# A change to a kernel

A Trainium2 kernel in raw Bass. Each change is traced through the code before it is run; then its result is given, and at the end why.

## The inputs

From the reference program:

~~~python
kernel_name = 'mk_adj_resnorm_d2_adj_r2_a6fed8'
_drawn_inputs = setup_inputs
def setup_inputs(seed: int=0):
    np.random.seed(seed)
    _w = jnp.asarray
    def _rec_inputs():
        import jax
        import jax.numpy as jnp
        _gk = jax.random.key(seed)
        x = -0.0005207 + 1.001 * jax.random.normal(jax.random.fold_in(_gk, 1), (4096, 128), jnp.float32)
        _a = jax.random.bernoulli(jax.random.fold_in(_gk, 2), 0.000976562, (4096, 4096))
        _a = jnp.logical_or(_a, jnp.swapaxes(_a, -1, -2))
        _a = jnp.logical_or(_a, jnp.eye(4096, dtype=bool))
        adj = _a.astype(jnp.int32)
        return (x, adj)
    x, adj = _rec_inputs()
    def _L0_gnn_setup():
        import jax, jax.numpy as jnp
        import numpy as np
        N = 4096
        D_IN = 128
        D_HID = 128
        D_OUT = 128
        key = jax.random.key(seed)
        k_x, k_a, k_q, k_k, k_v = jax.random.split(key, 5)
        X = jax.random.normal(k_x, (N, D_IN), dtype=jnp.float32)
        A = jax.random.randint(k_a, (N, N), 0, 2, dtype=jnp.int32)
        A = A * (1 - jnp.eye(N, dtype=jnp.int32))
        Wq = jax.random.normal(k_q, (D_IN, D_HID), dtype=jnp.float32) / 10.0
        Wk = jax.random.normal(k_k, (D_IN, D_HID), dtype=jnp.float32) / 10.0
        Wv = jax.random.normal(k_v, (D_IN, D_OUT), dtype=jnp.float32) / 10.0
        return {'X': X, 'A': A, 'Wq': Wq, 'Wk': Wk, 'Wv': Wv}
    _L0_gnn_all = _L0_gnn_setup()
    _L0_gnn_in = {k: v for k, v in _L0_gnn_all.items() if k in ('Wq', 'Wk', 'Wv')}
    del _L0_gnn_all
    def _L1_gnn_setup():
        import jax, jax.numpy as jnp
        import numpy as np
        N = 4096
        D_IN = 128
        D_OUT = 128
        NEG_INF = -9000000000000000.0
        key = jax.random.key(seed)
        k1, k2, k3, k4 = jax.random.split(key, 4)
        node_features = jax.random.normal(k1, (N, D_IN), dtype=jnp.float32)
        adjacency_matrix = jax.random.randint(k2, (N, N), 0, 2, dtype=jnp.int32)
        W = jax.random.normal(k3, (D_OUT, D_IN), dtype=jnp.float32) / np.sqrt(D_IN)
        b_W = jnp.zeros((D_OUT,), dtype=jnp.float32)
        a_vec = jax.random.normal(k4, (2 * D_OUT,), dtype=jnp.float32) / np.sqrt(2 * D_OUT)
        b_a = jnp.zeros((1,), dtype=jnp.float32)
        return {'node_features': node_features, 'adjacency_matrix': adjacency_matrix, 'W': W, 'b_W': b_W, 'a_vec': a_vec, 'b_a': b_a}
    _L1_gnn_all = _L1_gnn_setup()
    _L1_gnn_in = {k: v for k, v in _L1_gnn_all.items() if k in ('W', 'b_W', 'a_vec', 'b_a')}
    del _L1_gnn_all
    return {'x': x, 'adj': adj, 'L0_gnn_Wq': _L0_gnn_in['Wq'], 'L0_gnn_Wk': _L0_gnn_in['Wk'], 'L0_gnn_Wv': _L0_gnn_in['Wv'], 'L1_gnn_W': _L1_gnn_in['W'], 'L1_gnn_b_W': _L1_gnn_in['b_W'], 'L1_gnn_a_vec': _L1_gnn_in['a_vec'], 'L1_gnn_b_a': _L1_gnn_in['b_a']}
def setup_inputs(seed=0):
    import zlib
    import numpy as np
    out = dict(_drawn_inputs(seed))
    spreads = {'L1_gnn_b_W': (0.0, 0.1)}
    factors = {}
    for name, (base, spread) in spreads.items():
        noise = np.random.default_rng([zlib.crc32(name.encode()), seed]).standard_normal(out[name].shape)
        drawn = base * np.exp(spread * noise) if base else spread * noise
        out[name] = jnp.asarray(drawn.astype(out[name].dtype))
    for name, factor in factors.items():
        out[name] = (out[name] * factor).astype(out[name].dtype)
    return out
~~~

## The kernel

This version passes the check below. Parts that the changes do not touch are left out, as marked.

~~~python
from contextlib import ExitStack
import numpy as np
import concourse.bass as bass
from concourse import mybir
F32 = mybir.dt.float32
F16 = mybir.dt.float16
F8 = mybir.dt.float8e4
I32 = mybir.dt.int32
ALU = mybir.AluOpType
ACT = mybir.ActivationFunctionType
AX = mybir.AxisListType.X
P = 128
EPS = 1e-5
SLOPE = 0.2
MAX_EXP = 13.5
MAX_F = 1.7
V_SCALE = 1024.0
FLT_MAX = float(np.finfo(np.float32).max)
NEG = 9e15
CODE_SCALE, CODE_BIAS = 255.0, -254.0
BELOW = 1 - 2.0 ** -11
def graph_layers(nc, x, adj, Wq, Wk, Wv, W, b, a_vec, b_a, out, force_general=False):
    N, D = x.shape
    assert D == P and N == 4096
    T = N // P
    Q = 4
    QUADS = T // Q
    G = 4
    TG = T // G
    GW = TG * P
    HW = GW // 2
    U = 16
    S = G * U
    CW = 1024
    PW = 512
    CHUNKS = N // CW
    PARTS = 4
    LOADS = PARTS * CHUNKS * G
    SLOTS = 8
    NA = 3
    NE = 8
    CODES_AHEAD = 4
    EXPS_AT = (1, 2, 3, 4, 6, 8)
    HALVED = 3
    FIRST = QUADS - 4
    W2_AT, W2_KEPT_AT = (5, 8), (8, 11)
    SPREAD_AT, R_AT = (11, 13), (12, 14)
    ACC_AT, PROJECT_AT, FIN_AT, SQUARE_AT, VARY_AT = 4, 5, 8, 10, 12
    NEXT_HALF = 3
    U_READY, CENTRE_READY, BB_READY, M0_READY, CS_READY = 3, 5, 7, 8, 9
    DEN_READY, ROWS_READY, W2_READY = 10, 12, 13
    DIAG_AT = 40
# ... lines 53 to 62 left out
    with ExitStack() as ctx:
        def sb(name, shape, dt=F32):
            return ctx.enter_context(nc.sbuf_tensor(name, shape, dt))
        def sem(name):
            return ctx.enter_context(nc.semaphore(name))
        banks = ctx.enter_context(nc.psum_tensor("banks", [P, 8, 512], F32))
        bank = [banks[:, i, :] for i in range(8)]
        def wide(i):
            return banks[:, i:i + 2, :].rearrange("p b c -> p (b c)")
        def quad(i):
            return banks[:, i:i + 2, :].rearrange("p b (h c) -> p (b h) c", h=2)
        ps_acc = [[bank[0], bank[1]], [bank[2], bank[3]]]
        ps_y0 = [quad(0), quad(2)] + [quad(2)] * (QUADS - 2)
        ps_xt = [bank[7], bank[4], bank[6]] + [bank[7]] * (QUADS - 3)
        ps_at = [bank[4 + i][:, :].bitcast(F16) for i in range(NA)]
        ps_code = [bank[4 + i][:, :].bitcast(F8).rearrange("p (n b) -> p n b", b=2) for i in range(NA)]
        ps_row = bank[7]
        ps_row2 = bank[6]
        ps_exp = [bank[4 + i][:, 256:256 + 2 * Q].rearrange("p (k q) -> p k q", k=2) for i in range(2)]
        ps_u = bank[5]
        ps_m0 = bank[6]
        ps_cs = bank[3]
        ps_w2 = bank[7]
        ident = sb("ident", [P, P])
        ident16 = sb("ident16", [P, P], F16)
        ones = sb("ones", [P, P])
# ... lines 89 to 104 left out
        e_half = e_sb[:, :, :].rearrange("p k n -> p (k n)").bitcast(F16).rearrange(
            "p (k n h) -> p k n h", k=NE, h=2)
# ... lines 107 to 112 left out
        R = sb("R", [P, 2, GW])
        x_tr = sb("x_tr", [P, 4, Q * P])
        acc_t = sb("acc_t", [P, GW])
# ... lines 116 to 182 left out
        r_ready = sem("r_ready")
# ... lines 184 to 189 left out
        mm_done = sem("mm_done")
        acc_copied = sem("acc_copied")
        half_done = sem("half_done")
        fin_mm = sem("fin_mm")
        rden_ready = sem("rden_ready")
        y_ready = sem("y_ready")
# ... lines 196 to 205 left out
        def wait_xhat(eng, i):
            if i < 2:
                eng.wait_ge(xhat_ready, i + 1)
            else:
                eng.wait_ge(xhat_later, i - 1)
        def group_at(slot, offset):
            g, rest = divmod(slot - offset, U)
            return g - 1 if rest == 0 and 1 <= g < G else None
        def quad_tiles(i):
            return slice(Q * i, Q * (i + 1))
        QW = Q * P
# ... lines 217 to 246 left out
        KEPT = [4 * QUADS, 7 * QUADS]
        SCORED = [16, 10]
        VARIED = [25, 19]
        ROWS = [26, 20]
        def if_general(eng):
            eng.wait_ge(verdict, 14)
            return eng.If(eng.value_load(flag[0:1, 0:1]) != 0)
        def tensor_general(pe):
            made = [0]
            def product(ins):
                made[0] += 1
                ins.then_inc(g_made, 1)
                pe.wait_ge(g_kept, made[0])
            def turned(src):
                for i in range(QUADS):
                    for q in range(Q):
                        ins = nc.tensor.transpose(bank[0][:, q * P:(q + 1) * P], src[:, Q * i + q, :],
                                                  ident[:, :])
                    product(ins)
            def by_rows(w):
                for i in range(QUADS):
                    product(nc.tensor.matmul(bank[0][:, :], w[:, :], xhat_t[:, i * QW:(i + 1) * QW],
                                             start=True, stop=True))
            def by_cols(w, bias_row):
                for i in range(QUADS):
                    for q in range(Q):
                        t = Q * i + q
                        dst = bank[0][:, q * P:(q + 1) * P]
                        ins = nc.tensor.matmul(dst, xhat_t[:, t * P:(t + 1) * P], w[:, :], start=True,
                                               stop=bias_row is None)
                        if bias_row is not None:
                            ins = nc.tensor.matmul(dst, ones[0:1, :], bias_row[:, :], start=False, stop=True)
                    product(ins)
# ... lines 280 to 318 left out
                def keep(dst):
                    kept[0] += 1
                    act.wait_ge(g_made, kept[0])
                    nc.scalar.copy(dst, bank[0][:, :]).then_inc(g_kept, 1)
                def keep_all(dst):
                    for i in range(QUADS):
                        keep(dst(i))
                def cols(buf):
                    return lambda i: buf[:, i * QW:(i + 1) * QW]
                def by_tile(buf):
                    return lambda i: buf[:, Q * i:Q * (i + 1), :].rearrange("p q d -> p (q d)")
# ... lines 330 to 352 left out
        def sync_general(sp):
            with if_general(sp):
                for q in range(2):
                    sp.wait_ge(stored[q], 16 * G)
                sp.dma_start(wq, Wq).then_inc(g_loaded, 16)
                sp.dma_start(wk, Wk).then_inc(g_loaded, 16)
                sp.dma_start(x_sb[:, :, :], x_nat).then_inc(g_loaded, 16)
                sp.dma_start(w_t, W.rearrange("o d -> d o"), allow_slow_non_contiguous=True).then_inc(g_loaded, 16)
                sp.wait_ge(g_loaded, 64)
            for q in range(2):
                sp.wait_ge(stored[q], 16 * G)
        def gpsimd_general(pool):
            with if_general(pool):
                for n in range(2):
                    with pool.Fori(0, T) as t:
                        pool.wait_ge(g_vec[n], ROWS[n] * t + VARIED[n])
                        nc.gpsimd.tensor_tensor(frstd[:, 0, 0:1], frv[:, 0:1], minus_half[:, :],
                                                ALU.pow).then_inc(g_rstd[n], 1)
        def vector_general(dve):
            with if_general(dve):
# ... lines 373 to 376 left out
                        def step(ins):
                            done[0] += 1
                            ins.then_inc(g_vec[n], 1)
                            dve.wait_ge(g_vec[n], ROWS[n] * t + done[0])
# ... lines 381 to 430 left out
                nc.vector.tensor_scalar(s_col[:, :], bank[1][:, 0:T], cs[:, 0:1], None,
                                        ALU.add).then_inc(g_small, 1)
                dve.wait_ge(g_small, 2)
                tiles(1)
        with nc.Block() as block:
            @block.sync
            def _(sp):
                def load_x(i):
                    sp.dma_start(x_sb[:, quad_tiles(i), :], x_t[:, i, :, :]).then_inc(x_loaded[i], 16)
                def load(m):
                    n, part = divmod(m, PARTS)
                    g, c = divmod(n, CHUNKS)
                    k, h = divmod(part, 2)
                    col = c * CW + k * PW
                    if m >= SLOTS:
                        sp.wait_ge(codes_ready, m - SLOTS + 1)
                    sp.dma_start(a_parts[:, m % SLOTS, :, :],
                                 adj_t[:, 2 * g + h, :, col:col + PW]).then_inc(a_loaded[m % SLOTS], 16)
                def store(g, q):
                    if 2 * g + q < 2 * G - 1:
                        sp.wait_ge(out_ready, 2 * g + q + 1)
                    else:
                        sp.wait_ge(out_scaled, 2)
                    sp.dma_start(out_t[:, 2 * g + q, :, :], out_sb[:, quad_tiles(q), :]).then_inc(stored[q], 16)
                load_x(0)
                sp.dma_start(acol[:, :], a_cols, allow_slow_non_contiguous=True).then_inc(avec_loaded, 16)
                load_x(1)
                load(0)
                load_x(2)
                load(1)
                load_x(3)
                load(2)
                load(3)
                for i in range(4, QUADS):
# ... lines 465 to 479 left out
            def _(pool):
# ... lines 481 to 499 left out
                def biases():
                    pool.wait_ge(norm_ready, 1)
                    nc.gpsimd.tensor_scalar(bias[:, 2:3], norm_u[:, :], D ** 0.5, cs[:, 0:1],
                                            ALU.mult, ALU.add).then_inc(bias_ready, 1)
                    nc.gpsimd.tensor_scalar(bias[:, 0:1], norm_u[:, :], (1 - SLOPE) * D ** 0.5, None,
                                            ALU.mult).then_inc(bias_ready, 1)
                    nc.gpsimd.tensor_scalar(bias[:, 1:2], norm_u[:, :], -0.5 * D ** 0.5, float(np.log(V_SCALE)),
                                            ALU.mult, ALU.add).then_inc(bias_ready, 1)
                    pool.wait_ge(bias_ready, 1)
                    nc.gpsimd.tensor_scalar(bias[:, 3:4], bias[:, 2:3], 1 - SLOPE, None,
                                            ALU.mult).then_inc(bias_ready, 1)
                def root(i):
                    if i >= 2:
                        wait_xhat(pool, i - 2)
                        pool.wait_ge(aggr_ready, i - 1)
                        pool.wait_ge(rstd_ready, i - 1)
                        nc.gpsimd.tensor_scalar(rv[:, i % 2, :], mean_var[:, i % 2, :, 1], EPS, None,
                                                ALU.add).then_inc(rv_ready, 1)
                    pool.wait_ge(rv_ready, i + 1)
                    nc.gpsimd.tensor_tensor(rstd[:, i % 2, :], rv[:, i % 2, :],
                                            minus_half[:, :].broadcast_to([P, Q]), ALU.pow).then_inc(rstd_ready, 1)
                def divide(i):
                    pool.wait_ge(rstd_ready, i + 1)
                    nc.gpsimd.tensor_tensor(xhat_st[:, quad_tiles(i), :], xhat_st[:, quad_tiles(i), :],
                                            rstd[:, i % 2, :].unsqueeze(2).broadcast_to([P, Q, D + 2]),
                                            ALU.mult).then_inc(xhat_later, 1)
                def words(i):
                    ts = quad_tiles(i)
                    pool.wait_ge(exps_ready, 3 * i + 3)
                    nc.gpsimd.tensor_scalar(cr_half[:, :, ts, 1], cr_exp[:, :, ts], BELOW, None,
                                            ALU.mult).then_inc(words_ready, 1)
                    pool.wait_ge(words_ready, 2 * i + 1)
                    nc.gpsimd.tensor_tensor(cr_half[:, :, ts, 0], cr_exp[:, :, ts], cr_half[:, :, ts, 1],
                                            ALU.subtract).then_inc(words_ready, 1)
                def features(i, half=None):
                    ts, rs = quad_tiles(i), slice(0, Q)
                    made, kept = feat_ready, parts_ready
                    if half is not None:
                        ts, rs = slice(Q // 2 * half, Q // 2 * (half + 1)), slice(Q // 2 * half, Q // 2 * (half + 1))
                    if half == 0:
                        made, kept = feat_half, parts_half
                    f = feat[:, i % 2, rs, :]
                    n = rs.stop - rs.start
                    pool.wait_ge(exps_ready, 3 * i + 1)
                    wait_xhat(pool, i)
                    if i >= 2:
                        pool.wait_ge(parts_ready, 2 * (i - 1))
                    nc.gpsimd.tensor_tensor(f[:, :, 0:D - 1], xhat[:, ts, 0:D - 1],
                                            v_exp[:, ts].unsqueeze(2).broadcast_to([P, n, D - 1]),
                                            ALU.mult).then_inc(made, 1)
                    nc.gpsimd.tensor_copy(f[:, :, D - 1], v_exp[:, ts]).then_inc(made, 1)
                    pool.wait_ge(made, 2 * i + 2)
                    nc.gpsimd.tensor_copy(fh[:, ts, :], f).then_inc(kept, 1)
                    pool.wait_ge(kept, 2 * i + 1)
                    nc.gpsimd.tensor_tensor(fl[:, ts, :], f, fh[:, ts, :], ALU.subtract).then_inc(kept, 1)
# ... lines 555 to 568 left out
                        pool.wait_ge(stored[q], 16 * g)
                    nc.gpsimd.tensor_tensor(out_sb[:, quad_tiles(q), :], y[:, quad_tiles(q), :],
                                            frstd[:, q, :].unsqueeze(2).broadcast_to([P, Q, D]),
                                            ALU.mult).then_inc(out_ready, 1)
                biases()
                root(0)
                root(1)
                features(0, 0)
                features(0, 1)
                features(1)
                for i in (2, 3):
                    root(i)
                    divide(i)
                words(2)
# ... lines 583 to 603 left out
            def _(act):
# ... lines 605 to 608 left out
                act.dma_start(brow[:, :], b_row).then_inc(biases_loaded, 16)
                def copy_xt(i):
                    act.wait_ge(xt_ready, i + 1)
                    if i >= 4:
                        act.wait_ge(y0_ready, i - 3)
                    nc.scalar.copy(x_tr[:, i % 4, :], ps_xt[i][:, :]).then_inc(xt_copied, 1)
                def keep(i):
                    act.wait_ge(y0_ready, i + 1)
                    nc.scalar.copy(xhat_st[:, quad_tiles(i), :], ps_y0[i][:, :, 0:D + 2]).then_inc(y0_kept, 1)
                def exps(i):
                    ts = quad_tiles(i)
                    if i < 2:
                        act.wait_ge(cols_ready, i + 1)
                        act.wait_ge(bias_ready, 4)
                        act.wait_ge(at_half, i + 1)
                        exp_c, exp_r = ps_exp[i][:, 0, :], ps_exp[i][:, 1, :]
                    else:
                        wait_xhat(act, i)
                        exp_c, exp_r = cr_exp[:, 0, ts], cr_exp[:, 1, ts]
                    nc.scalar.activation(v_exp[:, ts], st_cols[:, ts, 1], ACT.Exp, bias=bias[:, 1:2],
                                         scale=1.0).then_inc(exps_ready, 1)
                    nc.scalar.activation(exp_r, st_cols[:, ts, 0], ACT.Exp, bias=bias[:, 3:4],
                                         scale=1 - SLOPE).then_inc(exps_ready, 1)
                    nc.scalar.activation(exp_c, st_cols[:, ts, 1], ACT.Exp, bias=bias[:, 0:1],
                                         scale=SLOPE - 1).then_inc(exps_ready, 1)
                def rows(g, h, src):
                    act.wait_ge(row_ready, 2 * g + h + 1)
                    if g >= 2:
                        act.wait_ge(p_ready, 2 * U * (g - 1))
                    nc.scalar.copy(R[:, g % 2, h * HW:(h + 1) * HW], src[:, :]).then_inc(r_ready, 1)
                def codes(m):
                    n, part = divmod(m, PARTS)
                    k, h = divmod(part, 2)
                    act.wait_ge(a_loaded[m % SLOTS], 16 * (m // SLOTS + 1))
                    if n >= 2:
                        act.wait_ge(at_ready, 4 * (n - 2) + 2 * (k + 1))
                    nc.scalar.activation(a8[:, n % 2, Q * h:Q * (h + 1), k * PW:(k + 1) * PW],
                                         a_parts[:, m % SLOTS, :, :],
                                         ACT.Relu, bias=code_bias[:, :], scale=CODE_SCALE,
                                         saturate=False).then_inc(codes_ready, 1)
                def copy_acc(g, h):
                    act.wait_ge(mm_done, 2 * U * (g + 1))
                    if g >= 1:
                        act.wait_ge(fin_mm, 2 * g)
                    nc.scalar.copy(acc_t[:, h * HW:(h + 1) * HW], ps_acc[g % 2][h][:, :]).then_inc(acc_copied, 1)
                def squares(g, q):
                    act.wait_ge(y_ready, 2 * g + q + 1)
                    if g >= 1:
                        act.wait_ge(frv_ready, 2 * g + q - 1)
                    for r in range(Q):
                        ins = nc.scalar.activation(junk[:, q, r, :], y[:, Q * q + r, :], ACT.Square,
                                                   accum_out=ss[:, q, r:r + 1])
                    ins.then_inc(ss_ready, 1)
                copy_xt(0)
                copy_xt(1)
                act.wait_ge(consts_ready, 12)
                codes(0)
                exps(0)
                exps(1)
                rows(0, 0, ps_row)
                copy_xt(2)
                codes(1)
                rows(0, 1, ps_row2)
                copy_xt(3)
# ... lines 673 to 691 left out
                        if (g := group_at(slot, SQUARE_AT + NEXT_HALF * q)) is not None:
                            squares(g, q)
                g = G - 1
                act.wait_ge(fin_mm, 2 * g)
                act.wait_ge(half_done, 1)
                nc.scalar.copy(acc_t[:, 0:HW], ps_acc[g % 2][0][:, :]).then_inc(acc_copied, 1)
                squares(g, 0)
                act.wait_ge(half_done, 2)
                for k in range(2):
                    cols = slice(k * HW // 2, (k + 1) * HW // 2)
                    nc.scalar.copy(acc_t[:, HW:GW][:, cols], ps_acc[g % 2][1][:, cols]).then_inc(acc_copied, 1)
                act.wait_ge(frv_ready, 2 * g)
                for r in range(2):
                    act.wait_ge(y_last, r + 1)
                    nc.scalar.activation(junk[:, 1, r, :], y[:, Q + r, :], ACT.Square,
                                         accum_out=ss[:, 1, r:r + 1]).then_inc(ss_ready, 1)
                act.wait_ge(frstd_ready, 2 * G)
                act.wait_ge(stored[1], 16 * g)
# ... lines 710 to 715 left out
            def _(dve):
                done = [0]
                def step(ins, s=vec_const):
                    done[0] += 1
                    ins.then_inc(s, 1)
                    dve.wait_ge(s, done[0])
# ... lines 722 to 727 left out
                dve.wait_ge(pe_const, 2)
                nc.vector.tensor_tensor(m0_t[:, :], ps_m0[:, 0:D], ident[:, :], ALU.add).then_inc(vec_const, 1)
                dve.wait_ge(pe_const, 3)
                nc.vector.tensor_copy(centre_u[:, D:D + 2], ps_u[:, 2:4]).then_inc(vec_const, 1)
# ... lines 732 to 734 left out
                nc.vector.scalar_tensor_tensor(out=bb[:, 0:1], in0=acol[:, 0:1], scalar=acol[:, 1:2], in1=bcol[:, :],
                                               op0=ALU.add, op1=ALU.mult).then_inc(vec_const, 1)
                nc.vector.tensor_tensor(bb[:, 1:2], u[:, 1:2], u[:, 1:2], ALU.mult).then_inc(vec_const, 1)
                done[0] += 2
# ... lines 739 to 747 left out
                def weights2(n):
                    dve.wait_ge(pe_const, 6 + n)
                    if n == 0:
                        step(nc.vector.tensor_copy(w_tc[:, :], ps_w2[:, 0:D]))
                        step(nc.vector.tensor_copy(brow_c[:, :], ps_w2[0:1, D:2 * D]))
                        assert done[0] == ROWS_READY
                    else:
                        step(nc.vector.tensor_copy(w2c_den[:, 0:D], ps_w2[:, 0:D]))
                        assert done[0] == W2_READY
# ... lines 757 to 790 left out
                def divide(i, cols):
                    ins = nc.vector.tensor_tensor(xhat_st[:, quad_tiles(i), cols], ps_y0[i][:, :, cols],
                                                  rstd[:, i % 2, :].unsqueeze(2).broadcast_to(
                                                      [P, Q, cols.stop - cols.start]), ALU.mult)
                    if cols.start == D:
                        ins.then_inc(cols_ready, 1)
                    else:
                        ins.then_inc(xhat_ready, 1)
                def words(i):
                    ts = quad_tiles(i)
                    dve.wait_ge(exps_ready, 3 * i + 3)
                    nc.vector.tensor_scalar(cr_half[:, :, ts, 1], ps_exp[i], BELOW, None,
                                            ALU.mult).then_inc(words_ready, 1)
                    dve.wait_ge(words_ready, 2 * i + 1)
                    nc.vector.tensor_tensor(cr_half[:, :, ts, 0], ps_exp[i], cr_half[:, :, ts, 1],
                                            ALU.subtract).then_inc(words_ready, 1)
                def edges(s, b):
                    g, t = divmod(s, U)
                    k = 2 * s + b
                    if b == 0:
                        dve.wait_ge(at_ready, s + 1)
                        if t == 0:
                            dve.wait_ge(r_ready, 2 * (g + 1))
                        if g == 0 and t % 2 == 0:
                            dve.wait_ge(words_ready, t + 2)
                    if k >= NE:
                        dve.wait_ge(mm_done, k - NE + 1)
                    nc.vector.scalar_tensor_tensor(out=e_sb[:, k % NE, :], in0=R[:, g % 2, :],
                                                   scalar=cr_word[:, 0, 2 * t + b:2 * t + b + 1],
                                                   in1=ps_code[s % NA][:, :, b], op0=ALU.max,
                                                   op1=ALU.mult).then_inc(p_ready, 1)
                def half_edges(s, b, h):
                    k = 2 * s + b
                    if b == 0:
                        dve.wait_ge(at_half if h == 0 else at_ready, s + 1)
                    dve.wait_ge(r_ready, h + 1)
                    cols = slice(h * HW, (h + 1) * HW)
                    nc.vector.scalar_tensor_tensor(out=e_sb[:, k, cols], in0=R[:, 0, cols], scalar=cr_word[:, 0, k:k + 1],
                                                   in1=ps_code[s][:, cols, b], op0=ALU.max,
                                                   op1=ALU.mult).then_inc(p_half if h == 0 else p_ready, 1)
                def divisors(g, q, ps):
                    dve.wait_ge(fin_mm, 2 * g + q + 1)
                    nc.vector.reciprocal(rden[:, q, :], ps[:, :, D]).then_inc(rden_ready, 1)
                def residuals(g, q, ps, rs):
                    n = 2 * g + q
                    if rs[0] == 0:
                        dve.wait_ge(rden_ready, n + 1)
                        if g >= 1:
                            dve.wait_ge(out_ready, n - 1)
                    for r in rs:
                        ins = nc.vector.scalar_tensor_tensor(out=y[:, Q * q + r, :], in0=ps[:, r, 0:D],
                                                             scalar=rden[:, q, r:r + 1],
                                                             in1=xhat[:, Q * n + r, :], op0=ALU.mult, op1=ALU.add)
                    if rs[-1] == Q - 1:
                        ins.then_inc(y_ready, 1)
                def variances(g, q):
                    n = 2 * g + q
                    dve.wait_ge(ss_ready, n + 1)
                    nc.vector.tensor_scalar(frv[:, Q * n:Q * (n + 1)], ss[:, q, :], 1.0 / D, EPS, ALU.mult,
                                            ALU.add).then_inc(frv_ready, 1)
                scores, inner = slice(D, D + 2), slice(0, D)
                stats(0)
                stats(1)
                dve.wait_ge(rstd_ready, 1)
                divide(0, scores)
                divide(0, inner)
                dve.wait_ge(rstd_ready, 2)
                divide(1, scores)
                words(0)
                words(1)
                half_edges(0, 0, 0)
                half_edges(0, 1, 0)
                divide(1, inner)
                half_edges(1, 0, 0)
                half_edges(1, 1, 0)
# ... lines 866 to 898 left out
                nc.vector.scalar_tensor_tensor(out=ext[:, 0:1], in0=norm_u[:, :], scalar=D ** 0.5, in1=ext[:, 0:1],
                                               op0=ALU.mult, op1=ALU.subtract).then_inc(verdict, 1)
                nc.vector.tensor_tensor(ext[:, 1:2], ext[:, 1:2], bias[:, 2:3], ALU.add).then_inc(verdict, 1)
                nc.vector.scalar_tensor_tensor(out=ext[:, 2:3], in0=norm_u[:, :], scalar=-0.5 * D ** 0.5,
                                               in1=ext[:, 2:3], op0=ALU.mult, op1=ALU.add).then_inc(verdict, 1)
                nc.vector.tensor_scalar(checks[:, T + 3:T + 4], ext[:, 3:4], 1.0, None, ALU.is_ge).then_inc(verdict, 1)
                dve.wait_ge(verdict, 8)
# ... lines 906 to 911 left out
                ps = quad(4)
                for k in range(2):
                    dve.wait_ge(fin_mm, 2 * g + 2 + k)
                    nc.vector.reciprocal(rden[:, 1, 2 * k:2 * k + 2], ps[:, 2 * k:2 * k + 2, D]).then_inc(rden_ready, 1)
                    dve.wait_ge(rden_ready, 2 * g + 2 + k)
                    dve.wait_ge(out_ready, 2 * g)
                    for r in (2 * k, 2 * k + 1):
                        nc.vector.scalar_tensor_tensor(out=y[:, Q + r, :], in0=ps[:, r, 0:D], scalar=rden[:, 1, r:r + 1],
                                                       in1=xhat[:, T - Q + r, :], op0=ALU.mult,
                                                       op1=ALU.add).then_inc(y_last, 1)
                for r in (2, 3):
                    dve.wait_ge(y_last, r + 1)
                    ins = nc.vector.bn_stats(bn[:, r, :], y[:, Q + r, :])
                ins.then_inc(bn_ready, 1)
                dve.wait_ge(ss_ready, 2 * G + 1)
                nc.vector.tensor_scalar(frv[:, T - Q:T - 2], ss[:, 1, 0:2], 1.0 / D, EPS, ALU.mult,
                                        ALU.add).then_inc(frv_last, 1)
                dve.wait_ge(bn_ready, QUADS + 1)
                nc.vector.scalar_tensor_tensor(out=moments[:, 0, 2:4], in0=bn[:, 2:4, 2], scalar=D * EPS,
                                               in1=bn[:, 2:4, 5], op0=ALU.add, op1=ALU.add).then_inc(moments_ready, 1)
                nc.vector.scalar_tensor_tensor(out=moments[:, 1, 2:4], in0=bn[:, 2:4, 1], scalar=-1.0,
                                               in1=bn[:, 2:4, 4], op0=ALU.mult, op1=ALU.mult).then_inc(moments_ready, 1)
                dve.wait_ge(moments_ready, 2 * 2 + 2)
                nc.vector.scalar_tensor_tensor(out=frv[:, T - 2:T], in0=moments[:, 0, 2:4], scalar=1.0 / D,
                                               in1=moments[:, 1, 2:4], op0=ALU.mult, op1=ALU.add).then_inc(frv_last, 1)
                dve.wait_ge(frv_last, 2)
                nc.vector.tensor_scalar(checks[:, 0:T], frv[:, :], FLT_MAX, None, ALU.is_le).then_inc(verdict, 1)
# ... lines 939 to 947 left out
                if force_general:
                    total += 1.0
                nc.vector.tensor_scalar(flag[:, :], ps_row[0:1, 0:1], total, None, ALU.not_equal).then_inc(verdict, 1)
                vector_general(dve)
            @block.tensor
            def _(pe):
                pe.wait_ge(consts_ready, 11)
                def x_turned(i):
                    pe.wait_ge(x_loaded[i], 16)
                    if i == 3:
                        pe.wait_ge(r_ready, 1)
                    elif i >= 4:
                        pe.wait_ge(xt_copied, i)
                    for q in range(Q):
                        ins = nc.tensor.transpose(ps_xt[i][:, q * P:(q + 1) * P], x_sb[:, Q * i + q, :], ident[:, :])
                    ins.then_inc(xt_ready, 1)
                def layer0(i):
                    pe.wait_ge(xt_copied, i + 1)
                    if i == 0:
                        pe.wait_ge(vec_const, M0_READY)
                    elif i == 1:
                        pe.wait_ge(vec_const, CS_READY)
                    elif i == 2:
                        pe.wait_ge(xhat_ready, 2)
                    elif i > 2:
                        pe.wait_ge(y0_kept, i - 2)
                    for q in range(Q):
                        ins = nc.tensor.matmul(ps_y0[i][:, q, 0:D + 2], x_tr[:, i % 4, q * P:(q + 1) * P],
                                               m0c_um[:, :], start=True, stop=True)
                    ins.then_inc(y0_ready, 1)
# ... lines 978 to 990 left out
                def weights(n):
                    if n == 0:
                        pe.wait_ge(avec_loaded, 16)
                        pe.wait_ge(w_loaded, 16)
                        nc.tensor.matmul(ps_u[:, 0:2], w_nat[:, :], acol[:, :], start=True,
                                         stop=True).then_inc(pe_const, 1)
                        pe.wait_ge(wv_loaded, 16)
                        nc.tensor.transpose(ps_m0[:, 0:D], wv[:, :], ident[:, :]).then_inc(pe_const, 1)
                        pe.wait_ge(vec_const, U_READY)
                        nc.tensor.matmul(ps_u[:, 2:4], centre, u[:, :], start=True, stop=True).then_inc(pe_const, 1)
                    else:
                        pe.wait_ge(vec_const, CENTRE_READY)
                        nc.tensor.matmul(ps_m0[:, 0:D + 2], m0_t[:, :], centre_u[:, :], start=True,
                                         stop=True).then_inc(pe_const, 1)
                        pe.wait_ge(vec_const, BB_READY)
                        pe.wait_ge(biases_loaded, 16 * 2)
                        nc.tensor.matmul(ps_cs[:, 0:2], ones[:, :], bb[:, :], start=True, stop=False,
                                         skip_group_check=True)
                        nc.tensor.matmul(ps_cs[:, 0:1], ones[0:1, :], ba[:, :], start=False, stop=True,
                                         skip_group_check=True).then_inc(pe_const, 1)
                def weights2(n):
                    if n == 0:
                        pe.wait_ge(xt_copied, QUADS)
                        nc.tensor.matmul(ps_w2[:, 0:D], w_nat[:, :], centre, start=True, stop=True)
                        nc.tensor.matmul(ps_w2[0:1, D:2 * D], bcol[:, :], centre, start=True,
                                         stop=True).then_inc(pe_const, 1)
                    else:
                        pe.wait_ge(vec_const, ROWS_READY)
                        nc.tensor.matmul(ps_w2[:, 0:D], less_last[:, :], w_tc[:, :], start=True, stop=False)
                        nc.tensor.matmul(ps_w2[:, 0:D], e_last[:, :], brow_c[:, :], start=False,
                                         stop=True).then_inc(pe_const, 1)
                def turn(s):
                    n, c = divmod(s, 4)
                    if c % 2 == 0:
                        pe.wait_ge(codes_ready, PARTS * n + c + 2)
                    if s == 2:
                        pe.wait_ge(r_ready, 2)
                    if s >= NA:
                        pe.wait_ge(p_ready, 2 * (s - NA + 1))
                    for r in range(TG):
                        ins = nc.tensor.transpose(ps_at[s % NA][:, r * P:(r + 1) * P],
                                                  a16[:, n % 2, r, c // 2, :, c % 2], ident16[:, :])
                    ins.then_inc(at_ready, 1)
                def half_turn(s, h):
                    pe.wait_ge(codes_ready, h + 1)
                    for r in range(Q * h, Q * (h + 1)):
                        ins = nc.tensor.transpose(ps_at[s][:, r * P:(r + 1) * P], a16[:, 0, r, 0, :, s], ident16[:, :])
                    ins.then_inc(at_half if h == 0 else at_ready, 1)
                def half_sums(s, h):
                    if h == 0:
                        if s == 0:
                            pe.wait_ge(xhat_ready, 1)
                            pe.wait_ge(parts_half, 2)
                        else:
                            pe.wait_ge(parts_ready, 2)
                    for b in range(2):
                        pe.wait_ge(p_half if h == 0 else p_ready, 2 * s + b + 1)
                        ins = products(s, b, h)
                        if h == 1:
                            ins.then_inc(mm_done, 1)
                def sums(s):
                    g, t = divmod(s, U)
                    if t == 0:
                        if g == 1:
                            pe.wait_ge(y0_kept, QUADS - 2)
                        else:
                            pe.wait_ge(y_ready, 2 * (g - 1))
                    if g == 0 and t % 2 == 0:
                        pe.wait_ge(parts_ready, 2 * (t // 2 + 1))
                    for b in range(2):
                        pe.wait_ge(p_ready, 2 * s + b + 1)
                        products(s, b, 0)
                        products(s, b, 1).then_inc(mm_done, 1)
                def products(s, b, h):
                    g, t = divmod(s, U)
                    k, j = 2 * s + b, 2 * t + b
                    cols = slice(h * HW, (h + 1) * HW)
                    for n, (f, part) in enumerate(((fl, 1), (fh, 1), (fh, 0))):
                        ins = nc.tensor.matmul(ps_acc[g % 2][h][:, :], f[:, j, :], e_half[:, k % NE, cols, part],
                                               start=(j == 0 and n == 0), stop=(j == T - 1 and n == 2))
                    return ins
                def project(g, q, ps):
                    pe.wait_ge(acc_copied, 2 * g + q + 1)
                    if q == 0:
                        pe.wait_ge(acc_copied, 2 * g + 2)
                    else:
                        pe.wait_ge(y_ready, 2 * g + 1)
                    projections(q, ps, range(Q)).then_inc(fin_mm, 1)
                def projections(q, ps, rs):
                    for r in rs:
                        c = (Q * q + r) * P
                        ins = nc.tensor.matmul(ps[:, r, 0:D + 1], acc_t[:, c:c + P], w2c_den[:, :], start=True,
                                               stop=True)
                    return ins
                def last_sums():
                    units = range(S - HALVED, S)
                    for s in units:
                        for b in range(2):
                            pe.wait_ge(p_ready, 2 * s + b + 1)
                            ins = products(s, b, 0)
                    ins.then_inc(half_done, 1)
                    for s in units:
                        for b in range(2):
                            ins = products(s, b, 1)
                        if s == S - HALVED:
                            pe.wait_ge(acc_copied, 2 * G - 1)
                            pe.wait_ge(y_ready, 2 * G - 2)
                            projections(0, quad(0), range(Q)).then_inc(fin_mm, 1)
                    ins.then_inc(half_done, 1)
                    for k in range(2):
                        pe.wait_ge(acc_copied, 2 * G + k)
                        projections(1, quad(4), range(2 * k, 2 * k + 2)).then_inc(fin_mm, 1)
                def keep_busy(ps, n):
                    for _ in range(n):
                        nc.tensor.matmul(ps[:, 0:P], ident16[:, :], ident16[:, :], start=True, stop=True)
                pe.wait_ge(vec_const, 1)
                keep_busy(bank[0], 8)
                x_turned(0)
                weights(0)
                x_turned(1)
                weights(1)
                keep_busy(bank[0], 4)
                layer0(0)
                layer0(1)
                half_turn(0, 0)
                half_turn(1, 0)
                x_turned(2)
                keep_busy(ps_row, 8)
                spread(0, 0, ps_row)
# ... lines 1120 to 1136 left out
                for slot in range(2, S):
                    if slot in W2_AT:
                        weights2(W2_AT.index(slot))
                    for h in range(2):
                        if slot % U == SPREAD_AT[h] and slot // U + 1 < G:
                            spread(slot // U + 1, h, ps_row)
                    for q in range(2):
                        if (g := group_at(slot, PROJECT_AT + NEXT_HALF * q)) is not None:
                            project(g, q, quad(2 * (g % 2)))
                    if FIRST < slot < S - NA:
                        turn(slot + NA)
                    if slot < S - HALVED:
                        sums(slot)
                    if slot + 3 < QUADS:
                        layer0(slot + 3)
                    if slot + 4 < QUADS:
                        x_turned(slot + 4)
                    if slot <= FIRST:
                        turn(slot + 2)
                    if slot == FIRST:
                        turn(slot + 3)
                last_sums()
                before = nc.cur_bb
                pe.br("pe_tail")
                nc.switch_bb("pe_general", parent=before)
                tensor_general(pe)
# ... lines 1163 to 1170 left out
_INS = ['x', 'adj', 'L0_gnn_Wq', 'L0_gnn_Wk', 'L0_gnn_Wv', 'L1_gnn_W', 'L1_gnn_b_W', 'L1_gnn_a_vec', 'L1_gnn_b_a']
def kernel(**inputs):
# ... lines 1173 to 1178 left out
    for name in _INS:
        a = _np.ascontiguousarray(inputs[name])
        arrays[f"in_{name}_dram"] = a
        args.append(nc.dram_tensor(f"in_{name}_dram", a.shape, _mybir.dt.from_np(a.dtype), kind="ExternalInput").ap())
    out = nc.dram_tensor("out_0_dram", inputs["x"].shape, _mybir.dt.float32, kind="ExternalOutput").ap()
# ... lines 1184 to 1187 left out
~~~

## The check

Each version is built for the chip and then run in the instruction-level simulator with its race detector on. The run must end, and the outputs must be finite and agree with the reference within bounds. A version can fail by a data race, a semaphore race, a deadlock, NaN or inf, wrong values, a read of memory that it has not written, or a refusal by the build. The simulator fills memory that was never written with NaN and refuses most reads of bytes that still belong to an earlier tile.

## Change 1, to the kernel above

~~~diff
--- before.py
+++ after.py
@@ -29,6 +29,7 @@
     TG = T // G
     GW = TG * P
     HW = GW // 2
+    QW4 = HW // 2
     U = 16
     S = G * U
     CW = 1024
@@ -42,7 +43,7 @@
     CODES_AHEAD = 4
     EXPS_AT = (1, 2, 3, 4, 6, 8)
     HALVED = 3
-    FIRST = QUADS - 4
+    LATE = QUADS + 1
     W2_AT, W2_KEPT_AT = (5, 8), (8, 11)
     SPREAD_AT, R_AT = (11, 13), (12, 14)
     ACC_AT, PROJECT_AT, FIN_AT, SQUARE_AT, VARY_AT = 4, 5, 8, 10, 12
@@ -454,8 +455,8 @@
                     sp.dma_start(out_t[:, 2 * g + q, :, :], out_sb[:, quad_tiles(q), :]).then_inc(stored[q], 16)
                 load_x(0)
                 sp.dma_start(acol[:, :], a_cols, allow_slow_non_contiguous=True).then_inc(avec_loaded, 16)
+                load(0)
                 load_x(1)
-                load(0)
                 load_x(2)
                 load(1)
                 load_x(3)
@@ -572,8 +573,8 @@
                                             ALU.mult).then_inc(out_ready, 1)
                 biases()
                 root(0)
+                features(0, 0)
                 root(1)
-                features(0, 0)
                 features(0, 1)
                 features(1)
                 for i in (2, 3):
@@ -660,9 +661,9 @@
                                                    accum_out=ss[:, q, r:r + 1])
                     ins.then_inc(ss_ready, 1)
                 copy_xt(0)
-                copy_xt(1)
                 act.wait_ge(consts_ready, 12)
                 codes(0)
+                copy_xt(1)
                 exps(0)
                 exps(1)
                 rows(0, 0, ps_row)
@@ -695,11 +696,12 @@
                 act.wait_ge(fin_mm, 2 * g)
                 act.wait_ge(half_done, 1)
                 nc.scalar.copy(acc_t[:, 0:HW], ps_acc[g % 2][0][:, :]).then_inc(acc_copied, 1)
-                squares(g, 0)
-                act.wait_ge(half_done, 2)
                 for k in range(2):
-                    cols = slice(k * HW // 2, (k + 1) * HW // 2)
+                    act.wait_ge(half_done, 2 + k)
+                    cols = slice(k * QW4, (k + 1) * QW4)
                     nc.scalar.copy(acc_t[:, HW:GW][:, cols], ps_acc[g % 2][1][:, cols]).then_inc(acc_copied, 1)
+                    if k == 0:
+                        squares(g, 0)
                 act.wait_ge(frv_ready, 2 * g)
                 for r in range(2):
                     act.wait_ge(y_last, r + 1)
@@ -854,9 +856,9 @@
                 dve.wait_ge(rstd_ready, 1)
                 divide(0, scores)
                 divide(0, inner)
+                words(0)
                 dve.wait_ge(rstd_ready, 2)
                 divide(1, scores)
-                words(0)
                 words(1)
                 half_edges(0, 0, 0)
                 half_edges(0, 1, 0)
@@ -1045,7 +1047,7 @@
                             pe.wait_ge(parts_ready, 2)
                     for b in range(2):
                         pe.wait_ge(p_half if h == 0 else p_ready, 2 * s + b + 1)
-                        ins = products(s, b, h)
+                        ins = products(s, b, halves[h])
                         if h == 1:
                             ins.then_inc(mm_done, 1)
                 def sums(s):
@@ -1059,15 +1061,17 @@
                         pe.wait_ge(parts_ready, 2 * (t // 2 + 1))
                     for b in range(2):
                         pe.wait_ge(p_ready, 2 * s + b + 1)
-                        products(s, b, 0)
-                        products(s, b, 1).then_inc(mm_done, 1)
-                def products(s, b, h):
+                        products(s, b, halves[0])
+                        products(s, b, halves[1]).then_inc(mm_done, 1)
+                def products(s, b, cols):
                     g, t = divmod(s, U)
                     k, j = 2 * s + b, 2 * t + b
-                    cols = slice(h * HW, (h + 1) * HW)
+                    h, first = divmod(cols.start, HW)
+                    to = slice(first, first + cols.stop - cols.start)
                     for n, (f, part) in enumerate(((fl, 1), (fh, 1), (fh, 0))):
-                        ins = nc.tensor.matmul(ps_acc[g % 2][h][:, :], f[:, j, :], e_half[:, k % NE, cols, part],
-                                               start=(j == 0 and n == 0), stop=(j == T - 1 and n == 2))
+                        ins = nc.tensor.matmul(ps_acc[g % 2][h][:, to], f[:, j, :], e_half[:, k % NE, cols, part],
+                                               start=(j == 0 and n == 0), stop=(j == T - 1 and n == 2),
+                                               skip_group_check=cols.stop - cols.start < HW)
                     return ins
                 def project(g, q, ps):
                     pe.wait_ge(acc_copied, 2 * g + q + 1)
@@ -1076,6 +1080,7 @@
                     else:
                         pe.wait_ge(y_ready, 2 * g + 1)
                     projections(q, ps, range(Q)).then_inc(fin_mm, 1)
+                halves = slice(0, HW), slice(HW, GW)
                 def projections(q, ps, rs):
                     for r in rs:
                         c = (Q * q + r) * P
@@ -1087,19 +1092,23 @@
                     for s in units:
                         for b in range(2):
                             pe.wait_ge(p_ready, 2 * s + b + 1)
-                            ins = products(s, b, 0)
-                    ins.then_inc(half_done, 1)
-                    for s in units:
-                        for b in range(2):
-                            ins = products(s, b, 1)
-                        if s == S - HALVED:
-                            pe.wait_ge(acc_copied, 2 * G - 1)
-                            pe.wait_ge(y_ready, 2 * G - 2)
-                            projections(0, quad(0), range(Q)).then_inc(fin_mm, 1)
+                            ins = products(s, b, slice(0, HW))
                     ins.then_inc(half_done, 1)
                     for k in range(2):
-                        pe.wait_ge(acc_copied, 2 * G + k)
-                        projections(1, quad(4), range(2 * k, 2 * k + 2)).then_inc(fin_mm, 1)
+                        for s in units:
+                            if s == S - 1:
+                                if k == 0:
+                                    pe.wait_ge(acc_copied, 2 * G - 1)
+                                    pe.wait_ge(y_ready, 2 * G - 2)
+                                    projections(0, quad(0), range(Q)).then_inc(fin_mm, 1)
+                                else:
+                                    pe.wait_ge(acc_copied, 2 * G)
+                                    projections(1, quad(4), range(2)).then_inc(fin_mm, 1)
+                            for b in range(2):
+                                ins = products(s, b, slice(HW + k * QW4, HW + (k + 1) * QW4))
+                        ins.then_inc(half_done, 1)
+                    pe.wait_ge(acc_copied, 2 * G + 1)
+                    projections(1, quad(4), range(2, 4)).then_inc(fin_mm, 1)
                 def keep_busy(ps, n):
                     for _ in range(n):
                         nc.tensor.matmul(ps[:, 0:P], ident16[:, :], ident16[:, :], start=True, stop=True)
@@ -1107,10 +1116,9 @@
                 keep_busy(bank[0], 8)
                 x_turned(0)
                 weights(0)
+                weights(1)
+                layer0(0)
                 x_turned(1)
-                weights(1)
-                keep_busy(bank[0], 4)
-                layer0(0)
                 layer0(1)
                 half_turn(0, 0)
                 half_turn(1, 0)
@@ -1143,7 +1151,7 @@
                     for q in range(2):
                         if (g := group_at(slot, PROJECT_AT + NEXT_HALF * q)) is not None:
                             project(g, q, quad(2 * (g % 2)))
-                    if FIRST < slot < S - NA:
+                    if LATE < slot < S - NA:
                         turn(slot + NA)
                     if slot < S - HALVED:
                         sums(slot)
@@ -1151,9 +1159,9 @@
                         layer0(slot + 3)
                     if slot + 4 < QUADS:
                         x_turned(slot + 4)
-                    if slot <= FIRST:
+                    if slot <= LATE:
                         turn(slot + 2)
-                    if slot == FIRST:
+                    if slot == LATE:
                         turn(slot + 3)
                 last_sums()
                 before = nc.cur_bb
~~~

### Trace

1. The diff, hunk by hunk.
 - `QW4 = HW // 2` is a new width. `FIRST` (QUADS - 4) goes and `LATE = QUADS + 1` arrives.
 - SP: `load(0)` moves ahead of `load_x(1)` (a_parts slot 0, a_loaded[0]).
 - Pool: `features(0, 0)` moves ahead of `root(1)` (feat_half, parts_half, rstd_ready).
 - ACT front: `copy_xt(1)` moves after `codes(0)` (bank 4, xt_copied).
 - ACT tail: the two bank 3 copies wait `half_done` 2 and 3, and `squares(g, 0)` falls between them.
 - DVE: `words(0)` moves ahead of `rstd_ready` 2.
 - PE: `products` takes a column slice; `halves` is defined; `last_sums` splits the second half into two quarters.
 - PE front: `weights(1)` and `layer0(0)` precede `x_turned(1)`, and four filler matmuls go.
 - PE loop: `LATE` replaces `FIRST` for the turns.

2. Sizes. T=32, Q=4, QUADS=8, TG=8, GW=1024, HW=512, QW4=256, S=64, U=16, NA=3, LATE=9. No printed line still uses `FIRST`. `halves` is bound in the tensor block before `half_sums` or `sums` is called, so the closure finds it.

3. SP. `load(0)` has m=0 < SLOTS, so it has no wait. Its buffer and semaphore are its own, and x loads use `x_loaded[i]`. Closed.

4. Front of PE and ACT: does a cycle appear? PE: x_turned(0) writes bank 7; weights(0) writes banks 5 and 6; weights(1) banks 6 and 3; layer0(0) waits `xt_copied` 1 and `vec_const` 8 and writes banks 0 and 1. Then x_turned(1) writes bank 4. ACT: copy_xt(0), codes(0), then copy_xt(1) on `xt_ready` 2. codes(0) needs only constants and a DMA, so ACT reaches copy_xt(1), and layer0(1) gets `xt_copied` 2. half_turn(0, 0) overwrites bank 4 only after that wait, so the copy out of bank 4 is finished. layer0(1) writes banks 2 and 3 after CS_READY, which follows the read of `ps_cs`. The removed filler carried no wait. Closed.

5. Pool and DVE: can `features(0, 0)` block `root(1)` for ever? It waits `exps_ready` 1 and `xhat_ready` 1. exps(0) waits `cols_ready` 1, `bias_ready` 4 and `at_half` 1; these come from divide(0, scores), biases() and half_turn(0, 0), none of which needs `rstd_ready` 2. DVE words(0) waits `exps_ready` 3, which exps(0) alone supplies. Then root(1) gives `rstd_ready` 2, divide(1, scores) gives `cols_ready` 2, and exps(1) proceeds. The internals of stats are left out, but the call to `stats(1)` already stands before these lines.

6. words(0) reads bank 4 columns 256 to 263. exps(0) wrote them after half_turn(0, 0), whose fp16 output ends at fp32 column 255. words(0) still precedes half_edges on the same queue. `words_ready` reaches 2, then 4. Pool's words(2) sits behind root(3), which waits `xhat_ready` 2, posted by divide(1, inner) after both DVE words calls. No mixed increment can meet the DVE waits.

7. The turns: is any missed or repeated? Slots 2 to 9 issue turn(4) to turn(11); slot 9 adds turn(12); slot 10 issues turn(13); slot 60 issues turn(63). Every s from 4 to 63 appears once. Slot 5 runs sums(5) and then turn(7), which waits `p_ready` 10, that is edges(4), done. PE slot 8 waits `vec_const` 12 in weights2(1), with turns through 9 already issued. The DVE loop body is left out, but edges(8) and edges(9) have their turns by then. No printed line makes a cycle.

8. `products`. (0,512) gives h=0, to=0:512; (512,1024) gives h=1; (512,768) gives h=1, to=0:256; (768,1024) gives h=1, first=256, to=256:512. The last units s=61, 62, 63 have j=26 to 31, so `start` is False and the quarter matmuls accumulate onto bits set by the earlier full-width ones. No matmul with `start` comes between in bank 3, so no bit there is cleared. The arithmetic is right. The narrow calls pass `skip_group_check`; what the builder does with it beyond that is not visible.

9. Tail counts. `half_done` becomes 1 after h=0, 2 after quarter 0, 3 after quarter 1. `acc_copied` becomes 7, 8, 9. At k=0, s=63, PE waits `acc_copied` 7, produced on `half_done` 1. At k=1, s=63, PE waits `acc_copied` 8, produced on `half_done` 2. The last projection waits 9. squares(3, 0) needs `y_ready` 7, which depends on the projection at k=0, already issued. No deadlock. acc_t columns 512:768 are exactly what tiles r=0,1 of q=1 read.

10. Who touches bank 3 after `half_done` 2? g=3, so `ps_acc[g % 2][1]` is bank 3. ACT runs `act.wait_ge(half_done, 2 + k)` with k=0, then `nc.scalar.copy(acc_t[:, HW:GW][:, cols], ps_acc[g % 2][1][:, cols])`: a read of bank 3, columns 0:256, all partitions. After posting `half_done` 2, PE enters k=1 at s=61 and issues products to bank 3, columns 256:512. Its waits: none for s=61 or s=62, since `p_ready` was met in the first pass. The wait `pe.wait_ge(acc_copied, 2 * G)` stands only at `s == S - 1`.

11. Could the disjoint columns make that safe? Two units of two b values and three matmuls each are 12 writes to bank 3, all free to run while ACT reads it. The Trainium skill's PSUM page says that TensorE writing and ScalarE reading one bank × quadrant at once raises a collision even at disjoint columns, and that readers then mostly get wrong data. Both operands cover all four quadrants. The old code released both ACT copies only after the final bank 3 matmul, so the ordering existed there and is gone here.

12. Does timing keep them apart? ACT has finished the h=0 copy, because PE waited `acc_copied` 7 before finishing quarter 0, and squares now comes after the copy. ACT is therefore parked on `half_done` 2 and starts as PE starts quarter 1. Nothing orders them and overlap is nearly certain.

13. The remaining tail: projections(1) for r=0,1 write bank 4 and for r=2,3 bank 5, so the DVE read of the first pair meets no PE write in its bank. projections(0) uses banks 0 and 1 while quarter sums use bank 3. Closed.

14. Weighing: the reordered front, the turns and the counts hold on the printed lines. The one fault is the bank 3 read by ACT against PE's quarter 1 matmuls for units 61 and 62, unordered on every schedule. Disjoint columns leave some doubt only if the conflict were judged by bytes. The forecast is a PSUM bank conflict reported as a data race.

Verdict before the run: it fails with a data race (chance of passing: 24 in 100).

### Result

The version failed with a data race.

~~~text
PsumBankConflict: PSUM bank conflict (core 0): Activation READ(banks) and the earlier PE WRITE(banks) both use PSUM bank 3, partitions 0-31, and nothing orders them: the earlier instruction is PE instruction #1443 and engine Activation is only synchronized with PE instructions through #1440.
Prior Instruction I-3707 :  PE Matmult out=[dt.float32@banks_set+1792:[[4096, 128], [1, 256]]] in=[dt.float16@e_sb_set+5632:[[16384, 128], [2, 256]], dt.float16@f_parts_set+3328:[[8192, 128], [1, 128]]] start_tensor_calc=False stop_tensor_calc=False tile_size=(128, 128) tile_position=(0, 0) 
Current Instruction I-805 : ACT TensorCopy wait:S[half_done]>=2 out=[dt.float32@acc_t_set+512:[[1024, 128], [1, 256]]] in=[dt.float32@banks_set+1536:[[4096, 128], [1, 256]]]  update:S[acc_copied]++1
~~~

## Trying a fix

Step 10 found this fault. The message's ACT TensorCopy, waiting half_done>=2, reads bank 3 from banks+1536; the earlier Matmult writes from +1792, column 256 of bank 3, as #1443, while ACT is synchronized only through #1440.

~~~diff
--- before.py
+++ after.py
@@ -1096,4 +1096,6 @@
                     ins.then_inc(half_done, 1)
                     for k in range(2):
+                        if k == 1:
+                            pe.wait_ge(acc_copied, 2 * G)
                         for s in units:
                             if s == S - 1:
@@ -1103,5 +1105,4 @@
                                     projections(0, quad(0), range(Q)).then_inc(fin_mm, 1)
                                 else:
-                                    pe.wait_ge(acc_copied, 2 * G)
                                     projections(1, quad(4), range(2)).then_inc(fin_mm, 1)
                             for b in range(2):
~~~

PE now waits acc_copied 8 before any quarter 1 matmul, so ACT's first read of bank 3 is finished. That copy needs only half_done 2, already posted, and precedes squares(g, 0), so no cycle arises. The second copy still waits half_done 3. Counts and projections are unchanged, and banks 4 and 5 separate the last DVE reads from PE writes. The left-out tail lines could still hide a second fault. Chance of passing: 91 in 100.

The patched version stopped with an error in the simulator.

~~~text
RuntimeError: Attempt to read from psum tensor banks but that data is in the middle of an accumulation group. 
~~~

### A second try, on top of the first

The bank conflict no longer shows; the simulator now refuses a read inside an accumulation group. It names banks but neither bank nor instruction. The likely reader is ACT's copy of bank 3. `products` opens that group at j == 0 over 512 columns without `skip_group_check`; only 256-wide calls that pass `skip_group_check` reach j == T - 1, n == 2. The likely reading is that these calls do not close the tracked group, and by construction quarter 0's `stop` covers half its columns. Change 1's quarter split set this off. Likely the repair must close the group at full width before either copy. Units 61 to 63 run full width and both copies wait for `half_done` 2. The moved projection and `squares` stay.

~~~diff
--- before.py
+++ after.py
@@ -698,5 +698,5 @@
                 nc.scalar.copy(acc_t[:, 0:HW], ps_acc[g % 2][0][:, :]).then_inc(acc_copied, 1)
                 for k in range(2):
-                    act.wait_ge(half_done, 2 + k)
+                    act.wait_ge(half_done, 2)
                     cols = slice(k * QW4, (k + 1) * QW4)
                     nc.scalar.copy(acc_t[:, HW:GW][:, cols], ps_acc[g % 2][1][:, cols]).then_inc(acc_copied, 1)
@@ -1071,6 +1071,5 @@
                     for n, (f, part) in enumerate(((fl, 1), (fh, 1), (fh, 0))):
                         ins = nc.tensor.matmul(ps_acc[g % 2][h][:, to], f[:, j, :], e_half[:, k % NE, cols, part],
-                                               start=(j == 0 and n == 0), stop=(j == T - 1 and n == 2),
-                                               skip_group_check=cols.stop - cols.start < HW)
+                                               start=(j == 0 and n == 0), stop=(j == T - 1 and n == 2))
                     return ins
                 def project(g, q, ps):
@@ -1095,20 +1094,15 @@
                             ins = products(s, b, slice(0, HW))
                     ins.then_inc(half_done, 1)
+                    for s in units:
+                        if s == S - 1:
+                            pe.wait_ge(acc_copied, 2 * G - 1)
+                            pe.wait_ge(y_ready, 2 * G - 2)
+                            projections(0, quad(0), range(Q)).then_inc(fin_mm, 1)
+                        for b in range(2):
+                            ins = products(s, b, halves[1])
+                    ins.then_inc(half_done, 1)
                     for k in range(2):
-                        if k == 1:
-                            pe.wait_ge(acc_copied, 2 * G)
-                        for s in units:
-                            if s == S - 1:
-                                if k == 0:
-                                    pe.wait_ge(acc_copied, 2 * G - 1)
-                                    pe.wait_ge(y_ready, 2 * G - 2)
-                                    projections(0, quad(0), range(Q)).then_inc(fin_mm, 1)
-                                else:
-                                    projections(1, quad(4), range(2)).then_inc(fin_mm, 1)
-                            for b in range(2):
-                                ins = products(s, b, slice(HW + k * QW4, HW + (k + 1) * QW4))
-                        ins.then_inc(half_done, 1)
-                    pe.wait_ge(acc_copied, 2 * G + 1)
-                    projections(1, quad(4), range(2, 4)).then_inc(fin_mm, 1)
+                        pe.wait_ge(acc_copied, 2 * G + k)
+                        projections(1, quad(4), range(2 * k, 2 * k + 2)).then_inc(fin_mm, 1)
                 def keep_busy(ps, n):
                     for _ in range(n):
~~~

Every product is 512 columns wide, so its stop covers what its start opened, and both ACT reads of bank 3 follow the last write there. half_done ends at 2, acc_copied still reaches 9 and fin_mm 9. squares(g, 0) needs only the projection issued before half_done 2, so it cannot block the second copy. The main risk left is a fault in the tail lines not printed. Chance of passing: 91 in 100.

The patched version passed the check.

The run confirms that the patched version passes the check; it was not run on a chip. Both copies of bank 3 now follow its last write. Given up is the quarter split, with the first copy before the remaining products. The second cause says the repair "must close the group at full width before either copy"; no run shows that "must", since dropping the flag alone was never run. Its reader and its reading of the flag stay likely.

## Why change 1 failed

The deciding rule, on the Trainium skill's PSUM page, goes by bank and quadrant, not by columns: a ScalarE read must be ordered against TensorE writes anywhere in that bank and quadrant. Before the change `half_done` 2 was posted only after the last bank 3 product, which protected both ACT copies.

The first try's wait, `pe.wait_ge(acc_copied, 2 * G)` ahead of quarter 1, supplied the missing order, and a second fault then showed. The simulator refuses a read of PSUM data whose accumulation group it still counts as open, so a tracked group has to be closed for the data before another engine reads it. The message names no instruction; the copy of quarter 0 is the likely reader. Before the change each product was full width, and the `stop` covered what the `start` had opened.

A chip would be harmed by the first fault if the accesses overlap: the page measured TensorE writes against ScalarE reads at disjoint columns as an error with mostly wrong reads. The second is a rule of the check: the page says that hardware allows a synchronised read of a partial sum. So the second try answers the check: nothing printed shows that a chip needed more for bank 3 than the order that the first try's wait gave.

The trace in hindsight. The forecast was right. Steps 10 and 11 decided it: the released ACT read, the missing PE wait for s=61 and s=62, and the bank rule that ignores columns. The result settles step 14's doubt whether the conflict is judged by bytes: it is not. Step 14 counted one fault, and the run of the first try showed a second; step 8 had left open what the builder does with `skip_group_check`, and the second message likely belongs there. Step 5 leaned on the left-out stats and step 7 on the left-out DVE loop. The patched version keeps the reordered front and the `LATE` turns and passed, so both hold in the simulator. "Nearly certain" overlap in step 12 is an estimate of timing; the message shows missing order, not measured overlap.

To carry over. When a PSUM accumulation is split by columns so that another engine can read one part early, check which bank the remaining matmuls write and whether a wait holds them back, then, for this check, whether the group is closed for the part that is read; disjoint columns of one bank and quadrant do not separate engines.
